# A change to a kernel

A Trainium2 kernel in Tile for eight cores. Each change is traced through the code before it is run; then its result is given, and at the end why.

## The inputs

From the reference program:

~~~python
kernel_name = 'mk_recurrent_d1_jaxref_r8_84aeb4'
~~~

The reference program's inputs, by name, type and shape, before any split over the cores:

~~~text
L0_attn_hidden_states: bfloat16 [4, 512, 512]
L0_attn_W_in: bfloat16 [2048, 512]
L0_attn_conv_w: bfloat16 [1024, 4]
L0_attn_conv_b: bfloat16 [1024]
L0_attn_Wx: bfloat16 [64, 1024]
L0_attn_dt_ln_w: bfloat16 [32]
L0_attn_b_ln_w: bfloat16 [16]
L0_attn_c_ln_w: bfloat16 [16]
L0_attn_Wdt: bfloat16 [1024, 32]
L0_attn_dt_bias: bfloat16 [1024]
L0_attn_A: bfloat16 [1024, 16]
L0_attn_D_param: bfloat16 [1024]
L0_attn_W_out: bfloat16 [512, 1024]
L0_ffn_w_gate: bfloat16 [1376, 512]
L0_ffn_w_up: bfloat16 [1376, 512]
L0_ffn_w_down: bfloat16 [512, 1376]
~~~

## The kernel

This version passes the check below.

~~~python
from concourse import mybir
import concourse.bass as bass
from concourse.libnrt import CoreAddress, get_dma_mask_from_physical
from concourse.replica_groups import logical_to_physical_core_id
AF = mybir.ActivationFunctionType
ALU = mybir.AluOpType
AX = mybir.AxisListType
BF = mybir.dt.bfloat16
F32 = mybir.dt.float32
POOL = mybir.EngineType.Pool
ACT = mybir.EngineType.Activation
G8 = [list(range(8))]
T = 512
H = 512
N = 16
R = 32
DJ = 4
IT = 6
CHUNKS = [(0, 128), (128, 256), (384, 128)]
UGS = [(0, 128), (128, 256), (384, 128)]
EXP_SET = "natural_log_exp_and_others"
SILU_SET = "silu_and_others"
def input_shard_spec():
    return {
        "L0_attn_hidden_states": (("core_a", "core_b"), None, None),
        "L0_attn_conv_w": ("hbm", None),
        "L0_attn_conv_b": ("hbm",),
        "L0_attn_Wx": (None, "hbm"),
        "L0_attn_Wdt": ("hbm", None),
        "L0_attn_dt_bias": ("hbm",),
        "L0_attn_A": ("hbm", None),
        "L0_attn_D_param": ("hbm",),
        "L0_attn_W_out": (None, "hbm"),
        "L0_ffn_w_gate": ("hbm", None),
        "L0_ffn_w_up": ("hbm", None),
        "L0_ffn_w_down": (None, "hbm"),
    }
def _route(arm, r):
    core = arm.logical - arm.logical % 8 + r
    phys = logical_to_physical_core_id(core, arm.node_id_4)
    dst = CoreAddress.from_physical(phys)
    mask = get_dma_mask_from_physical(arm.pa.phys, phys)
    return dict(pid=dst.pnc, routing_id=dst.rid, dma_engine_mask=mask)
def _incs(arm, src, dst):
    base = arm.logical - arm.logical % 8
    a = logical_to_physical_core_id(base + src, arm.node_id_4)
    b = logical_to_physical_core_id(base + dst, arm.node_id_4)
    return bin(get_dma_mask_from_physical(a, b)).count("1")
def kernel(tc, ins, outs):
    nc = tc.nc
    out = outs[0]
    g = {k.replace("L0_attn_", "").replace("L0_ffn_", ""): v for k, v in ins.items()}
    x_d = g["hidden_states"]
    NC_ = len(CHUNKS)
    with (
        tc.sbuf_pool(name="const", bufs=1) as cp,
        tc.sbuf_pool(name="work", bufs=2) as wp,
        tc.sbuf_pool(name="alias", bufs=1) as ap_,
        tc.sbuf_pool(name="hq", bufs=3) as hq,
        tc.psum_pool(name="psb", bufs=2) as psb,
        tc.psum_pool(name="psm", bufs=2) as psm,
        tc.psum_pool(name="psf", bufs=1) as psf,
        tc.psum_pool(name="psy", bufs=1) as psy,
        tc.tile_pool(name="dram", bufs=1, space=bass.MemoryType.DRAM) as dp,
        tc.manual_schedule(engines={ACT}),
    ):
        def C(shape, dt, name):
            return cp.tile(shape, dt, name=name)
        x_sb = ap_.tile([128, 4, H], BF, name="x_sb", tag="a1")
        xv = x_d[0, :, :].rearrange("(b p) h -> p b h", p=128)
        nc.scalar.dma_start(out=x_sb[:, 0, :], in_=xv[:, 0, :])
        convw_b = C([128, 4, 4], BF, "convw_b")
        nc.scalar.dma_start(out=convw_b[:], in_=g["conv_w"][:, :].rearrange("(j p) n -> p j n", p=128))
        nc.scalar.dma_start(out=x_sb[:, 1, :], in_=xv[:, 1, :])
        nc.scalar.preload_act_table_set(EXP_SET)
        nc.scalar.dma_start(out=x_sb[:, 2:4, :], in_=xv[:, 2:4, :])
        def vec4(name, w):
            t = C([128, 4, w], BF, name + "_sb")
            nc.sync.dma_start(out=t[:], in_=g[name][:, :].rearrange("(j p) n -> p j n", p=128))
            return t
        pid = nc.sync.partition_id()
        p = nc.sync.snap(pid % 2)
        wuT = ap_.tile([128, 4, 512], BF, name="wuT", tag="a2")
        wgT = C([128, 4, 512], BF, "wgT")
        wxT = C([128, 4, 64], BF, "wxT")
        woT = C([128, 4, 512], BF, "woT")
        fgT = C([128, 4, 688], BF, "fgT")
        fuT = C([128, 4, 688], BF, "fuT")
        fdT = C([128, IT, 512], BF, "fdT")
        Win = g["W_in"]
        nc.sync.dma_start_transpose(out=wuT[:], in_=Win[bass.ds(p * 512, 512), :])
        nc.sync.dma_start_transpose(out=wxT[:], in_=g["Wx"][:, :])
        rows = C([1, 512], BF, "rows")
        nc.sync.dma_start(out=rows[:], in_=g["conv_b"][:].rearrange("(o n) -> o n", o=1))
        wdt_b = vec4("Wdt", R)
        wdtT = C([33, 4, 128], BF, "wdtT")
        nc.sync.dma_start(out=wdtT[32:33, :, :], in_=g["dt_bias"][:].rearrange("(o j n) -> o j n", o=1, j=4))
        lnw = C([128, 64], BF, "lnw")
        for nm, o, w in (("dt_ln_w", 0, 32), ("b_ln_w", 32, 16), ("c_ln_w", 48, 16)):
            nc.sync.dma_start(
                out=lnw[:, o:o + w],
                in_=g[nm][:].rearrange("(o n) -> o n", o=1).to_broadcast([128, w]))
        A_b = vec4("A", N)
        D_b = C([128, 4], BF, "D_b")
        nc.sync.dma_start(out=D_b[:], in_=g["D_param"][:].rearrange("(j p) -> p j", p=128))
        xo = C([128, 4, 256], BF, "xo")
        ident = C([128, 128], BF, "ident")
        nc.gpsimd.memset(ident[:], 0.0)
        nc.gpsimd.affine_select(
            out=ident[:], in_=ident[:], compare_op=ALU.not_equal, fill=1.0, base=0,
            pattern=[[-1, 128]], channel_multiplier=1)
        eps5 = C([128, 1], F32, "eps5")
        nc.gpsimd.memset(eps5[:], 1e-5)
        mhalf = C([128, 8], F32, "mhalf")
        nc.gpsimd.memset(mhalf[:], -0.5)
        rinv = C([128, 3], F32, "rinv")
        nc.gpsimd.memset(rinv[:], 1.0 / 16)
        nc.gpsimd.memset(rinv[:, 0:1], 1.0 / 32)
        ones = C([1, 512], BF, "ones")
        nc.gpsimd.memset(ones[:], 1.0)
        uraw = C([128, 4, 3 + T], BF, "uraw")
        nc.gpsimd.memset(uraw[:, :, 0:3], 0.0)
        NA = 6
        LA = 4
        idx16 = C([128, 128, N], BF, "idx16")
        nc.gpsimd.tensor_copy(idx16[:], ident[:].rearrange("p (t o) -> p t o", o=1).to_broadcast([128, 128, N]))
        a_bufs = []
        for i in range(NA):
            t = C([128, 1024], F32, f"abuf{i}")
            tl = CHUNKS[0][1]
            nc.gpsimd.memset(t[:].rearrange("p (n t) -> p n t", t=tl)[:, :, 0:1], 0.0)
            a_bufs.append(t)
        zcol = C([128, 8], F32, "zcol")
        nc.gpsimd.memset(zcol[:], 0.0)
        gath = C([128, 8, 4, 256], BF, "gath")
        last_memset = nc.gpsimd.memset(gath[:].rearrange("p a b c -> p (a b c)").bitcast(F32), 0.0)
        cw_f = C([128, 4, 4], F32, "cw_f")
        dconv = ap_.tile([128, 4, 4, 128], BF, name="dconv", tag="a3")
        dD = C([128, 4, 128], BF, "dD")
        A_f = C([128, 4, N], F32, "A_f")
        D_f = C([128, 4], F32, "D_f")
        xnT = C([128, 4, T], BF, "xnT")
        st = C([128, 4, 6], F32, "st")
        mv = C([128, 4, 2], F32, "mv")
        rs = C([128, 4], F32, "rs")
        xn = x_sb
        u = C([128, 4, T], BF, "u")
        gs = C([128, 4, T], BF, "gs")
        fga = C([128, IT, T], BF, "fga")
        delta = C([128, 4, T], F32, "delta")
        diagB = C([128, 4, 128, N], BF, "diagB")
        duT = C([128, 4, 512], BF, "duT")
        Cbc = C([128, N, T], BF, "Cbc")
        ssm_s = C([128, 4, 64], F32, "ssm_s")
        ssm_r = C([128, 4, 64], F32, "ssm_r")
        s_r = C([128, 4, 256], BF, "s_r")
        f_r = C([128, 4, 256], BF, "f_r")
        gsil = C([128, 4, 256], BF, "gsil")
        act = fga
        p0 = C([128, 4, N], BF, "p0")
        a0 = C([128, 4, N], F32, "a0")
        ct_d = dp.tile([N, T], BF, name="ct_d")
        def ln_a(b):
            nc.vector.bn_stats(st[:, b, :], x_sb[:, b, :])
            nc.vector.bn_aggr(mv[:, b, :], st[:, b, :])
            nc.scalar.activation(rs[:, b:b + 1], mv[:, b, 1:2], AF.Ln, bias=eps5[:])
            nc.scalar.activation(rs[:, b:b + 1], rs[:, b:b + 1], AF.Exp, scale=-0.5)
        lst = {}
        def ln_x(b):
            nc.vector.tensor_scalar(
                xn[:, b, :], x_sb[:, b, :], mv[:, b, 0:1], rs[:, b:b + 1],
                ALU.subtract, ALU.mult)
        def ln_t(b):
            pt = psm.tile([128, 4, 128], BF, name="pt", tag="mm")
            for k in range(4):
                nc.tensor.transpose(pt[:, k, :], xn[:, b, k * 128:(k + 1) * 128], ident[:])
            lst[b] = pt
        def ln_e(b):
            nc.vector.tensor_copy(xnT[:, :, b * 128:(b + 1) * 128], lst[b][:])
        def u_mm(t0, tl, j0):
            w = 4 if tl == 128 else 2
            pu = psb.tile([128, w, 1024 // w], F32, name="pu", tag="pb")
            for jj in range(w):
                j = j0 + jj
                for k in range(4):
                    nc.tensor.matmul(pu[:, jj, 0:tl], wuT[:, k, j * 128:(j + 1) * 128],
                                     xnT[:, k, t0:t0 + tl], start=k == 0, stop=k == 3)
            lst["u", j0] = pu
        def u_ev(t0, tl, j0):
            w = 4 if tl == 128 else 2
            nc.vector.tensor_copy(uraw[:, j0:j0 + w, 3 + t0:3 + t0 + tl], lst["u", j0][:, :, 0:tl])
        def c_mm(t0, tl, j0):
            w = 4 if tl == 128 else 2
            pc = psb.tile([128, w, 1024 // w], F32, name="pu", tag="pb")
            for jj in range(w):
                j = j0 + jj
                for k in range(4):
                    nc.tensor.matmul(pc[:, jj, 0:tl], dconv[:, j, k, :],
                                     uraw[:, j, t0 + k:t0 + k + tl], start=k == 0, stop=False)
                nc.tensor.matmul(pc[:, jj, 0:tl], rows[0:1, j * 128:(j + 1) * 128],
                                 ones[:, 0:tl], start=False, stop=True)
            nc.scalar.activation(u[:, j0:j0 + w, t0:t0 + tl], pc[:, :, 0:tl], AF.Silu)
        fst = {}
        lazy = {}
        def fsb():
            if "f" not in lazy:
                lazy["f"] = ap_.tile([128, 2, 4, 256], BF, name="f_sb", tag="a2")
            return lazy["f"]
        def ssb():
            if "s" not in lazy:
                lazy["s"] = ap_.tile([128, 2, 4, 256], BF, name="s_sb", tag="a3")
            return lazy["s"]
        def u2_mm(t0):
            pu = psf.tile([128, 4, 128], F32, name="pu2", tag="ff")
            for j in range(4):
                for k in range(4):
                    nc.tensor.matmul(pu[:, j, :], wuT[:, k, j * 128:(j + 1) * 128],
                                     xnT[:, k, t0:t0 + 128], start=k == 0, stop=k == 3)
            fst[0] = pu
        def u2_ev(t0):
            nc.scalar.copy(uraw[:, :, 3 + t0:3 + t0 + 128], fst[0][:])
        def conv2_mm(t0):
            pc = psf.tile([128, 4, 128], F32, name="pc2", tag="ff")
            for j in range(4):
                for k in range(4):
                    nc.tensor.matmul(pc[:, j, :], dconv[:, j, k, :],
                                     uraw[:, j, t0 + k:t0 + k + 128], start=k == 0, stop=False)
                nc.tensor.matmul(pc[:, j, :], rows[0:1, j * 128:(j + 1) * 128],
                                 ones[:, 0:128], start=False, stop=True)
            fst[0] = pc
        def conv2_ev(t0):
            nc.scalar.copy(u[:, :, t0:t0 + 128], fst[0][:])
        def ssm_mm(t0, tl):
            nb = tl // 128
            pss = psf.tile([128, 4, 64], F32, name="pss", tag="ff")
            for bb in range(nb):
                for j in range(4):
                    nc.tensor.matmul(pss[:, bb, :], u[:, j, t0 + bb * 128:t0 + (bb + 1) * 128],
                                     wxT[:, j, :], start=j == 0, stop=j == 3)
            b0 = t0 // 128
            nc.vector.tensor_copy(ssm_s[:, b0:b0 + nb, :], pss[:, 0:nb, :])
        def gate_mm(j):
            pg = psf.tile([128, T], F32, name="pg", tag="ff")
            for k in range(4):
                nc.tensor.matmul(pg[:], wgT[:, k, j * 128:(j + 1) * 128], xnT[:, k, :], start=k == 0, stop=k == 3)
            fst[0] = pg
        def gate_ev(j):
            nc.scalar.copy(gs[:, j, :], fst[0][:])
        nst = {}
        def norm_a(c):
            t0, tl = CHUNKS[c]
            b0, nb = t0 // 128, tl // 128
            sm = wp.tile([128, nb, 64], F32, name="sm", tag=f"sm{nb}")
            nc.vector.tensor_add(sm[:], ssm_s[:, b0:b0 + nb, :], ssm_r[:, b0:b0 + nb, :])
            sq = wp.tile([128, nb, 64], F32, name="sq", tag=f"sq{nb}")
            nc.vector.tensor_mul(sq[:], sm[:], sm[:])
            ss = wp.tile([128, nb, 3], F32, name="ss", tag=f"ss{nb}")
            nc.vector.reduce_sum(ss[:, :, 0:1], sq[:, :, 0:32], axis=AX.X)
            nc.vector.reduce_sum(ss[:, :, 1:3], sq[:, :, 32:64].rearrange("p b (g n) -> p b g n", g=2), axis=AX.X)
            nc.vector.tensor_mul(ss[:], ss[:], rinv[:].rearrange("p (o g) -> p o g", o=1).to_broadcast([128, nb, 3]))
            nc.vector.tensor_scalar(ss[:], ss[:], 1e-6, None, ALU.add)
            rr = wp.tile([128, nb, 3], F32, name="rr", tag=f"rr{nb}")
            nc.gpsimd.tensor_tensor(rr[:].rearrange("p b g -> p (b g)"), ss[:].rearrange("p b g -> p (b g)"),
                                    mhalf[:, 0:3 * nb], ALU.pow)
            sw = wp.tile([128, nb, 64], F32, name="sw", tag=f"sw{nb}")
            nc.vector.tensor_mul(sw[:], sm[:], lnw[:].rearrange("p (o g) -> p o g", o=1).to_broadcast([128, nb, 64]))
            nbt = wp.tile([128, nb, 96], BF, name="nb", tag=f"nb{nb}")
            nc.gpsimd.memset(nbt[:, :, 32:64], 1.0)
            nc.vector.tensor_mul(nbt[:, :, 0:32], sw[:, :, 0:32], rr[:, :, 0:1].to_broadcast([128, nb, 32]))
            nc.vector.tensor_mul(nbt[:, :, 64:96].rearrange("p b (g n) -> p b g n", g=2),
                                 sw[:, :, 32:64].rearrange("p b (g n) -> p b g n", g=2),
                                 rr[:, :, 1:3].rearrange("p b (g o) -> p b g o", o=1).to_broadcast([128, nb, 2, 16]))
            ptn = psm.tile([96, nb, 128], BF, name="ptn", tag="mm")
            for bb in range(nb):
                nc.tensor.transpose(ptn[:, bb, :], nbt[:, bb, :], ident[:])
            smT = wp.tile([96, tl], BF, name="smT", tag=f"smT{nb}")
            nc.vector.tensor_copy(smT[:], ptn[:].rearrange("p b t -> p (b t)"))
            nc.sync.dma_start(out=ct_d[:, t0:t0 + tl], in_=smT[80:96, :])
            for h in range(2):
                nc.sync.dma_start(
                    out=Cbc[:, h * 8:h * 8 + 8, t0:t0 + tl],
                    in_=ct_d[h * 8:h * 8 + 8, t0:t0 + tl].rearrange("(o n) t -> o n t", o=1).to_broadcast([128, 8, tl]))
            nst[c] = (nbt, smT)
        def mk_diag(c, bb):
            t0, tl = CHUNKS[c]
            nbt, _ = nst[c]
            nc.vector.tensor_tensor(
                diagB[:, t0 // 128 + bb, :, :], idx16[:],
                nbt[:, bb, 64:80].rearrange("p (o n) -> p o n", o=1).to_broadcast([128, 128, N]),
                ALU.mult)
        zst = {}
        y2 = ap_.tile([128, 4, T], BF, name="y2", tag="a1")
        def nb_z(c, j0):
            t0, tl = CHUNKS[c]
            w = 2 if c == 0 else 512 // tl
            _, smT = nst[c]
            pz = psm.tile([128, w, tl], F32, name="pz", tag="mm")
            for jj in range(w):
                nc.tensor.matmul(pz[:, jj, :], wdtT[:, j0 + jj, :], smT[0:33, :], start=True, stop=True)
            zt = wp.tile([128, 512], F32, name="zt", tag="zt")[:, 0:w * tl].rearrange("p (w t) -> p w t", w=w)
            nc.vector.tensor_scalar(zt, pz[:], 40.0, None, ALU.min)
            zst[c, j0] = (pz, zt)
        def nb_sp(c, j0):
            pz, zt = zst[c, j0]
            nc.scalar.activation(zt, zt, AF.Exp)
            nc.scalar.activation(zt, zt, AF.Ln, bias=1.0)
        def nb_du(c, j0):
            t0, tl = CHUNKS[c]
            w = 2 if c == 0 else 512 // tl
            js = slice(j0, j0 + w)
            pz, zt = zst[c, j0]
            nc.vector.tensor_tensor(delta[:, js, t0:t0 + tl], zt, pz[:], ALU.max)
            du = wp.tile([128, 512], BF, name="du", tag="du")[:, 0:w * tl].rearrange("p (w t) -> p w t", w=w)
            nc.vector.tensor_mul(du, delta[:, js, t0:t0 + tl], u[:, js, t0:t0 + tl])
            zst[c, j0] = du
        def nb_T(c, j0):
            t0, tl = CHUNKS[c]
            w, nb = (2 if c == 0 else 512 // tl), tl // 128
            du = zst[c, j0]
            ptd = psm.tile([128, nb, w, 128], BF, name="ptd", tag="mm")
            for b2 in range(nb):
                for jj in range(w):
                    nc.tensor.transpose(ptd[:, b2, jj, :], du[:, jj, b2 * 128:(b2 + 1) * 128], ident[:])
            zst[c, j0] = ptd
        def nb_ev(c, j0):
            t0, tl = CHUNKS[c]
            b0, w, nb = t0 // 128, (2 if c == 0 else 512 // tl), tl // 128
            ptd = zst[c, j0]
            nc.scalar.copy(duT[:, b0:b0 + nb, j0 * 128:(j0 + w) * 128],
                           ptd[:].rearrange("p b j t -> p b (j t)"))
        def a0_mul(c):
            t0, tl = CHUNKS[c]
            nc.vector.tensor_tensor(a0[:], A_f[:], delta[:, :, t0:t0 + 1].to_broadcast([128, 4, N]), ALU.mult)
        def a0_exp(c):
            nc.scalar.activation(a0[:], a0[:], AF.Exp)
        lay = [CHUNKS[0][1]] * NA
        pyt = psy.tile([128, 512], F32, name="pyt")
        order = [(c, j, gr) for c, (t0, tl) in enumerate(CHUNKS) for j in range(4) for gr in range(N * tl // 1024)]
        ngrp = len(order)
        first = {c: order.index((c, 0, 0)) for c in range(NC_)}
        first[NC_] = ngrp
        pbs, hs, qs = {}, {}, {}
        def gparams(gi):
            c, j, gr = order[gi]
            t0, tl = CHUNKS[c]
            G = 1024 // tl
            return c, j, gr, t0, tl, G, gr * G
        def g_exps(gi):
            c, j, gr, t0, tl, G, n0 = gparams(gi)
            k = gi % NA
            at = a_bufs[k][:].rearrange("p (n t) -> p n t", t=tl)
            if lay[k] != tl:
                lay[k] = tl
                nc.scalar.activation(at[:, :, 0:1], zcol[:, 0:G].rearrange("p (g o) -> p g o", o=1), AF.Copy)
            for i in range(G):
                nc.scalar.activation(at[:, i, 1:tl], delta[:, j, t0 + 1:t0 + tl], AF.Exp,
                                     scale=A_f[:, j, n0 + i:n0 + i + 1])
        def g_b(gi):
            c, j, gr, t0, tl, G, n0 = gparams(gi)
            b0, nb = t0 // 128, tl // 128
            pb = psb.tile([128, G, tl], F32, name="pb", tag="pb")
            per = 512 // tl
            for np_ in range(2):
                s0 = np_ * per
                for bb in range(nb):
                    nc.tensor.matmul(
                        pb[:, s0:s0 + per, bb * 128:(bb + 1) * 128],
                        duT[:, b0 + bb, j * 128:(j + 1) * 128],
                        diagB[:, b0 + bb, :, n0 + s0:n0 + s0 + per].rearrange("p t n -> p n t"),
                        start=True, stop=True)
                if c > 0:
                    nc.tensor.matmul(pb[:, s0:s0 + per, 0], ident[:],
                                     p0[:, j, n0 + s0:n0 + s0 + per],
                                     start=False, stop=True, skip_group_check=True)
            pbs[gi] = pb
        def g_scan(gi):
            c, j, gr, t0, tl, G, n0 = gparams(gi)
            h = hq.tile([128, G, tl], BF, name="h", tag="h")
            nc.vector.tensor_tensor_scan(
                h[:].rearrange("p n t -> p (n t)"), a_bufs[gi % NA][:],
                pbs.pop(gi)[:].rearrange("p n t -> p (n t)"), 0.0, ALU.mult, ALU.add)
            hs[gi] = h
        def g_carry(gi):
            c, j, gr, t0, tl, G, n0 = gparams(gi)
            if c + 1 < NC_:
                nc.gpsimd.tensor_copy(p0[:, j, n0:n0 + G], hs[gi][:, :, tl - 1])
        def g_q(gi, eng):
            c, j, gr, t0, tl, G, n0 = gparams(gi)
            q = hq.tile([128, G, tl], BF, name="q", tag="q")
            h = hs.pop(gi)
            qs[gi] = q
            return eng.tensor_tensor(q[:], h[:], Cbc[:, n0:n0 + G, t0:t0 + tl], ALU.mult)
        def py_of(gi):
            c, j, gr, t0, tl, G, n0 = gparams(gi)
            return pyt[:, (j % 2) * 256:(j % 2) * 256 + tl]
        def g_sum(gi):
            c, j, gr, t0, tl, G, n0 = gparams(gi)
            py = py_of(gi)
            if gr == 0:
                nc.tensor.matmul(py, dD[:, j, :], u[:, j, t0:t0 + tl], start=True, stop=False)
            q = qs.pop(gi)
            for i in range(G):
                nc.tensor.matmul(py, ident[:], q[:, i, :], start=False, stop=n0 + i == N - 1)
        def g_y(gi):
            c, j, gr, t0, tl, G, n0 = gparams(gi)
            if n0 + G == N:
                ys = y2[:, j, t0:t0 + tl]
                if c == NC_ - 1:
                    nc.vector.tensor_mul(ys, py_of(gi), gs[:, j, t0:t0 + tl])
                else:
                    nc.scalar.copy(ys, py_of(gi))
        def carry(c, j):
            nc.gpsimd.tensor_tensor(p0[:, j, :], p0[:, j, :], a0[:, j, :], ALU.mult)
        def gating(c):
            t0, tl = CHUNKS[c]
            if c != NC_ - 1:
                nc.vector.tensor_mul(y2[:, :, t0:t0 + tl], y2[:, :, t0:t0 + tl], gs[:, :, t0:t0 + tl])
        ost = {}
        def op_mm(b, j0, j1):
            if j0 == 0:
                ost[b] = psm.tile([128, 512], F32, name="po", tag="mm")
            for j in range(j0, j1):
                nc.tensor.matmul(ost[b][:], y2[:, j, b * 128:(b + 1) * 128], woT[:, j, :],
                                 start=j == 0, stop=j == 3)
        def op_ev(b):
            nc.scalar.copy(ssb()[:, :, b, :], ost.pop(b)[:].rearrange("p (f h) -> p f h", f=2))
        def ffn_gate(it):
            i0 = it * 128 if it < 5 else 560
            pg = psf.tile([128, T], F32, name="fg", tag="ff")
            for k in range(4):
                nc.tensor.matmul(pg[:], fgT[:, k, i0:i0 + 128], xnT[:, k, :], start=k == 0, stop=k == 3)
            fst[0] = pg
        def ffn_gate_ev(it):
            nc.scalar.copy(fga[:, it, :], fst[0][:])
        def silus():
            nc.scalar.preload_act_table_set(SILU_SET)
            t0, tl = UGS[-1]
            nc.scalar.activation(u[:, :, t0:T], u[:, :, t0:T], AF.Silu)
            nc.scalar.activation(gs[:], gs[:], AF.Silu)
            for hh in range(2):
                s = slice(hh * 3, hh * 3 + 3)
                nc.scalar.activation(fga[:, s, :], fga[:, s, :], AF.Silu)
            nc.scalar.preload_act_table_set(EXP_SET)
        def ffn_up(it):
            i0 = it * 128 if it < 5 else 560
            pu = psf.tile([128, T], F32, name="fu", tag="ff")
            for k in range(4):
                nc.tensor.matmul(pu[:], fuT[:, k, i0:i0 + 128], xnT[:, k, :], start=k == 0, stop=k == 3)
            fst[0] = pu
        def ffn_up_ev(it):
            nc.vector.tensor_mul(act[:, it, :], fst[0][:], fga[:, it, :])
        def ffn_down(b):
            pd = psf.tile([128, 512], F32, name="pd", tag="ff")
            for it in range(IT):
                nc.tensor.matmul(pd[:], act[:, it, b * 128:(b + 1) * 128], fdT[:, it, :],
                                 start=it == 0, stop=it == IT - 1)
            fst[0] = pd
        def ffn_down_ev(b):
            nc.scalar.copy(fsb()[:, :, b, :], fst[0][:].rearrange("p (f h) -> p f h", f=2))
        def send_peer(cc, dst, src, sem):
            for arm in tc.SwitchCoreId([POOL], n=128):
                me = arm.logical % 8
                cc.remote_dma(dst, src, remote_sem=cc.sems[sem], **_route(arm, me ^ 1))
            cc.wait_inc(cc.sems[sem], 16, acquire=[dst], expected_ns=1500)
        def late_weights():
            nc.sync.dma_start_transpose(out=wgT[:], in_=Win[bass.ds(p * 512 + 1024, 512), :])
            nc.sync.dma_start_transpose(out=fgT[:], in_=g["w_gate"][:, :])
            nc.sync.dma_start_transpose(out=fuT[:], in_=g["w_up"][:, :])
            for half in range(2):
                o0 = p * 256 if half == 0 else 256 - p * 256
                nc.sync.dma_start_transpose(
                    out=fdT[:, 0:5, half * 256:(half + 1) * 256],
                    in_=g["w_down"][bass.ds(o0, 256), 0:640])
                nc.sync.dma_start_transpose(
                    out=fdT[:, 5:6, half * 256:(half + 1) * 256],
                    in_=g["w_down"][bass.ds(o0, 256), 560:688])
                nc.sync.dma_start_transpose(
                    out=woT[:, :, half * 256:(half + 1) * 256],
                    in_=g["W_out"][bass.ds(o0, 256), :])
            nc.gpsimd.memset(fdT[0:80, 5, :], 0.0)
            nc.sync.dma_start(
                out=xo[:], in_=x_d[0, :, bass.ds(p * 256, 256)].rearrange("(b p) h -> p b h", p=128))
        def pin(ins, behind):
            tc.add_manual_dep(ins, behind.ins.name, mybir.DependencyInfo(
                mybir.DependencyClass.NoSync, mybir.DependencyReason.DATA), reason="order")
        def dconv_v(j):
            for k in range(4):
                nc.vector.tensor_scalar(dconv[:, j, k, :], ident[:], cw_f[:, j, k:k + 1], None, ALU.mult)
        b1, b2 = UGS[0][1] // 128, UGS[-1][0] // 128
        early = tc.manual_schedule(engines={mybir.EngineType.PE, mybir.EngineType.DVE})
        early.__enter__()
        warm = psf.tile([128, 512], F32, name="warm", tag="ff")
        for i in range(52):
            nc.tensor.matmul(warm[:, 0:128], ident[:], ident[:], start=True, stop=True)
        ln_a(0)
        nc.vector.tensor_copy(cw_f[:], convw_b[:])
        dconv_v(0)
        for k in range(4):
            nc.scalar.mul(dconv[:, 3, k, :], ident[:], cw_f[:, 3, k:k + 1])
        ln_x(0)
        ln_t(0)
        dconv_v(1)
        ln_e(0)
        ln_a(1)
        u_mm(*UGS[0], 0)
        dconv_v(2)
        ln_x(1)
        ln_t(1)
        ln_a(2)
        u_ev(*UGS[0], 0)
        ln_e(1)
        ln_x(2)
        ln_a(3)
        nc.scalar.preload_act_table_set(SILU_SET)
        with tc.collective(replica_groups=G8, alternate_barrier_sems=True, shared_outs=[ssm_r[:]], sems=2) as cc:
            pin(cc.barrier_signals[0], last_memset)
            c_mm(*UGS[0], 0)
            ln_t(2)
            ln_e(2)
            ln_x(3)
            ssm_mm(*UGS[0])
            send_peer(cc, ssm_r[:, 0:b1, :], ssm_s[:, 0:b1, :], 0)
            u_mm(*UGS[1], 0)
            u_ev(*UGS[1], 0)
            u_mm(*UGS[1], 2)
            u_ev(*UGS[1], 2)
            ln_t(3)
            ln_e(3)
            ptw = psm.tile([128, 4, 128], BF, name="ptw", tag="mm")
            for j in range(4):
                nc.tensor.transpose(ptw[0:32, j, :], wdt_b[:, j, :], ident[:])
            nc.vector.tensor_copy(wdtT[0:32, :, :], ptw[0:32, :, :])
            nc.vector.tensor_copy(A_f[:], A_b[:])
            c_mm(*UGS[1], 0)
            norm_a(0)
            nb_z(0, 0)
            nb_z(0, 2)
            c_mm(*UGS[1], 2)
            nc.scalar.preload_act_table_set(EXP_SET)
            ssm_mm(*UGS[1])
            send_peer(cc, ssm_r[:, b1:b2, :], ssm_s[:, b1:b2, :], 1)
        late_weights()
        for j0 in (0, 2):
            nb_sp(0, j0)
        for j0 in (0, 2):
            nb_du(0, j0)
            nb_T(0, j0)
            nb_ev(0, j0)
            if j0 == 0:
                mk_diag(0, 0)
        nc.vector.tensor_copy(D_f[:], D_b[:])
        for j in range(4):
            nc.vector.tensor_scalar(dD[:, j, :], ident[:], D_f[:, j:j + 1], None, ALU.mult)
        early.__exit__(None, None, None)
        pre, post = {}, {}
        def P(i, f, *a):
            pre.setdefault(i, []).append((f, a))
        def Q(i, f, *a):
            post.setdefault(i, []).append((f, a))
        def run(d, i):
            for f, a in d.pop(i, []):
                f(*a)
        def slot(i, g_end=ngrp):
            run(pre, i)
            if 0 <= i - 2 < ngrp:
                g_sum(i - 2)
            if 0 <= i - 3 < ngrp:
                g_y(i - 3)
            if i + 1 < ngrp:
                g_b(i + 1)
            if i + LA < ngrp:
                g_exps(i + LA)
            if i < ngrp:
                g_scan(i)
            r = None
            if 0 <= i - 1 < ngrp:
                g_carry(i - 1)
                r = g_q(i - 1, nc.gpsimd)
            run(post, i)
            return r
        t2 = UGS[-1][0]
        for a_, i in ((0, 0), (2, 1)):
            Q(i, nb_z, 1, a_)
            P(i + 1, nb_sp, 1, a_)
            Q(i + 1 + (a_ > 0), nb_du, 1, a_)
            Q(i + 2 + (a_ > 0), nb_T, 1, a_)
            P(i + 3 + (a_ > 0), nb_ev, 1, a_)
        Q(3, a0_mul, 1)
        P(5, a0_exp, 1)
        Q(4, mk_diag, 1, 0)
        Q(5, mk_diag, 1, 1)
        Q(2, u2_mm, t2)
        P(3, u2_ev, t2)
        Q(3, conv2_mm, t2)
        P(4, conv2_ev, t2)
        for j in range(4):
            Q(4 + j, gate_mm, j)
            P(5 + j, gate_ev, j)
        for it in range(IT):
            Q(8 + it, ffn_gate, it)
            P(9 + it, ffn_gate_ev, it)
        S2 = 14
        P(S2, silus)
        Q(S2 + 1, ssm_mm, *UGS[-1])
        for it in range(IT):
            Q(S2 + 1 + it, ffn_up, it)
            Q(S2 + 2 + it, ffn_up_ev, it)
        for b in range(4):
            Q(S2 + 8 + b, ffn_down, b)
            P(S2 + 9 + b, ffn_down_ev, b)
        Q(first[1] - 2, carry, 1, 0)
        man = tc.manual_schedule(engines={POOL, mybir.EngineType.PE, mybir.EngineType.DVE})
        with man:
            g_b(0)
            for gi in range(LA):
                g_exps(gi)
            norm_a(1)
            for gi in range(7):
                slot(gi)
            lastq = slot(7)
            with tc.collective(replica_groups=G8, alternate_barrier_sems=True, shared_outs=[s_r[:], f_r[:], gath[:], ssm_r[:, 3:4, :]], sems=2 + 2 * NC_) as cc:
                def f_exchange():
                    send_peer(cc, f_r[:], fsb()[:, 1, :, :], 0)
                def f_sum():
                    nc.vector.tensor_add(gsil[:], fsb()[:, 0, :, :], f_r[:])
                def f_silu():
                    nc.scalar.preload_act_table_set(SILU_SET)
                    nc.scalar.activation(gsil[:], gsil[:], AF.Silu)
                def s_send(c):
                    t0, tl = CHUNKS[c]
                    bs = slice(t0 // 128, (t0 + tl) // 128)
                    send_peer(cc, s_r[:, bs, :], ssb()[:, 1, bs, :], 2 + c)
                def comb(c):
                    t0, tl = CHUNKS[c]
                    bs = slice(t0 // 128, (t0 + tl) // 128)
                    nbk = tl // 128
                    t1 = wp.tile([128, nbk, 256], BF, name="t1", tag=f"t1{nbk}")
                    nc.vector.tensor_add(t1[:], ssb()[:, 0, bs, :], s_r[:, bs, :])
                    nc.vector.tensor_mul(t1[:], t1[:], gsil[:, bs, :])
                    nc.vector.tensor_add(gath[:, 0, bs, :], t1[:], xo[:, bs, :])
                def gsend(c):
                    t0, tl = CHUNKS[c]
                    bs = slice(t0 // 128, (t0 + tl) // 128)
                    for arm in tc.SwitchCoreId([POOL], n=128):
                        me = arm.logical % 8
                        if me != 0:
                            cc.remote_dma(gath[:, me, bs, :],
                                          gath[:, 0, bs, :], remote_sem=cc.sems[2 + NC_ + c], **_route(arm, 0))
                        else:
                            n = sum(_incs(arm, r, 0) for r in range(1, 8))
                            cc.wait_inc(cc.sems[2 + NC_ + c], n, acquire=[gath[:, 1:8, bs, :]], expected_ns=3000)
                    ov = out[:, t0:t0 + tl, :].rearrange("b (k p) (f h) -> p b f k h", p=128, f=2)
                    if tl == 128:
                        for h in range(4):
                            (nc.scalar if c == NC_ - 1 and h % 2 else nc.sync).dma_start(
                                out=out[h, t0:t0 + 128, :].rearrange("p (f h) -> p f h", f=2),
                                in_=gath[:, 2 * h:2 * h + 2, t0 // 128, :])
                    else:
                        for r in range(8):
                            nc.sync.dma_start(out=ov[:, r // 2, r % 2, :, :], in_=gath[:, r, bs, :])
                def ssm_last():
                    send_peer(cc, ssm_r[:, 3:4, :], ssm_s[:, 3:4, :], 1)
                Q(S2 + 2, ssm_last)
                Q(S2 + 4, norm_a, 2)
                Q(S2 + 4, mk_diag, 2, 0)
                Q(S2 + 4, nb_z, 2, 0)
                P(S2 + 5, nb_sp, 2, 0)
                Q(S2 + 5, nb_du, 2, 0)
                Q(S2 + 5, a0_mul, 2)
                Q(S2 + 6, nb_T, 2, 0)
                P(S2 + 7, nb_ev, 2, 0)
                P(S2 + 7, a0_exp, 2)
                for c in range(1, NC_):
                    gpj = N * CHUNKS[c][1] // 1024
                    for j in range(4):
                        if first[c] + j * gpj - 2 >= 8:
                            Q(first[c] + j * gpj - 2, carry, c, j)
                Q(S2 + 2, gating, 0)
                Q(S2 + 3, op_mm, 0, 0, 4)
                P(S2 + 4, op_ev, 0)
                Q(S2 + 5, s_send, 0)
                Q(S2 + 12, f_exchange)
                Q(S2 + 13, f_sum)
                P(S2 + 15, f_silu)
                e1 = first[2]
                Q(e1 + 2, gating, 1)
                Q(e1 + 3, op_mm, 1, 0, 4)
                P(e1 + 4, op_ev, 1)
                Q(e1 + 4, op_mm, 2, 0, 4)
                P(e1 + 5, op_ev, 2)
                Q(e1 + 5, s_send, 1)
                Q(e1 + 6, comb, 1)
                Q(e1 + 7, gsend, 1)
                Q(S2 + 15, comb, 0)
                Q(S2 + 16, gsend, 0)
                for gi in range(8, ngrp):
                    slot(gi)
                g_q(ngrp - 1, nc.vector)
                g_y(ngrp - 3)
                op_mm(3, 0, 3)
                g_sum(ngrp - 2)
                g_sum(ngrp - 1)
                g_y(ngrp - 1)
                op_mm(3, 3, 4)
                op_ev(3)
                s_send(2)
                comb(2)
                gsend(2)
~~~

## The check

Each version is built for the chip and then run in the instruction-level simulator with its race detector on. The run must end, and the outputs must be finite and agree with the reference within bounds. A version can fail by a data race, a semaphore race, a deadlock, NaN or inf, wrong values, a read of memory that it has not written, or a refusal by the build. The simulator fills memory that was never written with NaN and refuses most reads of bytes that still belong to an earlier tile. Tile gives a tile its slot at its first write; tiles of one tag take their slots in the order in which the code first writes them, while other ready work may be reordered; a deadlock over slots is found when the kernel is built. The race detector takes semaphore waits and drains, with what follows from them, as order. Queue order serves between TensorE's matmuls and transposes, except in the row-tile case below; on another engine it does not order a compute instruction's write after an earlier compute instruction's read, whatever the distance. It also counts as data races, when nothing orders them, two engines on one PSUM bank and 32-partition quadrant, reads included; two matmuls from different row tiles of one tiling mode into one bank and quadrant; and two Pool instructions in which different Q7 cores both read or both write the same 16 partitions, the cores being counted from each operand's start partition. A wait on an engine's compute instruction covers its earlier compute instructions. Most reads of SBUF or PSUM bytes last written under another tensor's name are refused, padding included.

## Change 1, to the kernel above

~~~diff
--- before.py
+++ after.py
@@ -72,8 +72,9 @@
         convw_b = C([128, 4, 4], BF, "convw_b")
         nc.scalar.dma_start(out=convw_b[:], in_=g["conv_w"][:, :].rearrange("(j p) n -> p j n", p=128))
         nc.scalar.dma_start(out=x_sb[:, 1, :], in_=xv[:, 1, :])
+        nc.scalar.dma_start(out=x_sb[:, 2, :], in_=xv[:, 2, :])
         nc.scalar.preload_act_table_set(EXP_SET)
-        nc.scalar.dma_start(out=x_sb[:, 2:4, :], in_=xv[:, 2:4, :])
+        nc.scalar.dma_start(out=x_sb[:, 3, :], in_=xv[:, 3, :])
         def vec4(name, w):
             t = C([128, 4, w], BF, name + "_sb")
             nc.sync.dma_start(out=t[:], in_=g[name][:, :].rearrange("(j p) n -> p j n", p=128))
@@ -160,9 +161,13 @@
         p0 = C([128, 4, N], BF, "p0")
         a0 = C([128, 4, N], F32, "a0")
         ct_d = dp.tile([N, T], BF, name="ct_d")
-        def ln_a(b):
+        def ln_a(b, act=True):
             nc.vector.bn_stats(st[:, b, :], x_sb[:, b, :])
             nc.vector.bn_aggr(mv[:, b, :], st[:, b, :])
+            if not act:
+                nc.vector.tensor_scalar(rs[:, b:b + 1], mv[:, b, 1:2], 1e-5, None, ALU.add)
+                nc.gpsimd.tensor_tensor(rs[:, b:b + 1], rs[:, b:b + 1], mhalf[:, 0:1], ALU.pow)
+                return
             nc.scalar.activation(rs[:, b:b + 1], mv[:, b, 1:2], AF.Ln, bias=eps5[:])
             nc.scalar.activation(rs[:, b:b + 1], rs[:, b:b + 1], AF.Exp, scale=-0.5)
         lst = {}
@@ -175,8 +180,8 @@
             for k in range(4):
                 nc.tensor.transpose(pt[:, k, :], xn[:, b, k * 128:(k + 1) * 128], ident[:])
             lst[b] = pt
-        def ln_e(b):
-            nc.vector.tensor_copy(xnT[:, :, b * 128:(b + 1) * 128], lst[b][:])
+        def ln_e(b, act=False):
+            (nc.scalar.copy if act else nc.vector.tensor_copy)(xnT[:, :, b * 128:(b + 1) * 128], lst[b][:])
         def u_mm(t0, tl, j0):
             w = 4 if tl == 128 else 2
             pu = psb.tile([128, w, 1024 // w], F32, name="pu", tag="pb")
@@ -376,6 +381,14 @@
         def g_scan(gi):
             c, j, gr, t0, tl, G, n0 = gparams(gi)
             h = hq.tile([128, G, tl], BF, name="h", tag="h")
+            if gi == 0:
+                pb, hg = pbs.pop(gi), G // 2
+                for hh in range(2):
+                    nc.vector.tensor_tensor_scan(
+                        h[:, hh * hg:hh * hg + hg, :].rearrange("p n t -> p (n t)"), a_bufs[0][:, hh * 512:hh * 512 + 512],
+                        pb[:, hh * hg:hh * hg + hg, :].rearrange("p n t -> p (n t)"), 0.0, ALU.mult, ALU.add)
+                hs[gi] = h
+                return
             nc.vector.tensor_tensor_scan(
                 h[:].rearrange("p n t -> p (n t)"), a_bufs[gi % NA][:],
                 pbs.pop(gi)[:].rearrange("p n t -> p (n t)"), 0.0, ALU.mult, ALU.add)
@@ -490,64 +503,70 @@
         early = tc.manual_schedule(engines={mybir.EngineType.PE, mybir.EngineType.DVE})
         early.__enter__()
         warm = psf.tile([128, 512], F32, name="warm", tag="ff")
-        for i in range(52):
-            nc.tensor.matmul(warm[:, 0:128], ident[:], ident[:], start=True, stop=True)
+        def warmup(n):
+            for i in range(n):
+                nc.tensor.matmul(warm[:, 0:128], ident[:], ident[:], start=True, stop=True)
+        def dconv_a(j):
+            for k in range(4):
+                nc.scalar.mul(dconv[:, j, k, :], ident[:], cw_f[:, j, k:k + 1])
+        warmup(42)
         ln_a(0)
         nc.vector.tensor_copy(cw_f[:], convw_b[:])
-        dconv_v(0)
-        for k in range(4):
-            nc.scalar.mul(dconv[:, 3, k, :], ident[:], cw_f[:, 3, k:k + 1])
         ln_x(0)
         ln_t(0)
+        dconv_a(3)
+        ln_a(1)
+        ln_e(0)
+        dconv_v(0)
+        ln_x(1)
+        warmup(6)
+        ln_t(1)
+        ln_e(1, True)
+        ln_a(2)
+        ln_x(2)
+        ln_t(2)
         dconv_v(1)
-        ln_e(0)
-        ln_a(1)
+        dconv_a(2)
+        warmup(4)
         u_mm(*UGS[0], 0)
-        dconv_v(2)
-        ln_x(1)
-        ln_t(1)
-        ln_a(2)
+        ln_e(2, True)
         u_ev(*UGS[0], 0)
-        ln_e(1)
-        ln_x(2)
-        ln_a(3)
         nc.scalar.preload_act_table_set(SILU_SET)
         with tc.collective(replica_groups=G8, alternate_barrier_sems=True, shared_outs=[ssm_r[:]], sems=2) as cc:
             pin(cc.barrier_signals[0], last_memset)
+            u_mm(*UGS[1], 0)
             c_mm(*UGS[0], 0)
-            ln_t(2)
-            ln_e(2)
-            ln_x(3)
+            u_ev(*UGS[1], 0)
+            u_mm(*UGS[1], 2)
             ssm_mm(*UGS[0])
             send_peer(cc, ssm_r[:, 0:b1, :], ssm_s[:, 0:b1, :], 0)
-            u_mm(*UGS[1], 0)
-            u_ev(*UGS[1], 0)
-            u_mm(*UGS[1], 2)
             u_ev(*UGS[1], 2)
-            ln_t(3)
-            ln_e(3)
             ptw = psm.tile([128, 4, 128], BF, name="ptw", tag="mm")
             for j in range(4):
                 nc.tensor.transpose(ptw[0:32, j, :], wdt_b[:, j, :], ident[:])
             nc.vector.tensor_copy(wdtT[0:32, :, :], ptw[0:32, :, :])
+            c_mm(*UGS[1], 0)
+            ln_a(3, False)
             nc.vector.tensor_copy(A_f[:], A_b[:])
-            c_mm(*UGS[1], 0)
-            norm_a(0)
-            nb_z(0, 0)
-            nb_z(0, 2)
             c_mm(*UGS[1], 2)
             nc.scalar.preload_act_table_set(EXP_SET)
             ssm_mm(*UGS[1])
             send_peer(cc, ssm_r[:, b1:b2, :], ssm_s[:, b1:b2, :], 1)
+            norm_a(0)
+            nb_z(0, 0)
+            nb_z(0, 2)
+            mk_diag(0, 0)
         late_weights()
         for j0 in (0, 2):
             nb_sp(0, j0)
-        for j0 in (0, 2):
-            nb_du(0, j0)
-            nb_T(0, j0)
-            nb_ev(0, j0)
-            if j0 == 0:
-                mk_diag(0, 0)
+        nb_du(0, 0)
+        nb_T(0, 0)
+        nb_ev(0, 0)
+        nb_du(0, 2)
+        nb_T(0, 2)
+        ln_x(3)
+        ln_t(3)
+        ln_e(3)
         nc.vector.tensor_copy(D_f[:], D_b[:])
         for j in range(4):
             nc.vector.tensor_scalar(dD[:, j, :], ident[:], D_f[:, j:j + 1], None, ALU.mult)
@@ -612,7 +631,9 @@
         man = tc.manual_schedule(engines={POOL, mybir.EngineType.PE, mybir.EngineType.DVE})
         with man:
             g_b(0)
-            for gi in range(LA):
+            g_exps(0)
+            nb_ev(0, 2)
+            for gi in range(1, LA):
                 g_exps(gi)
             norm_a(1)
             for gi in range(7):
~~~

### Trace

1. Hunks in order.
(a) The `x_sb[:, 2:4, :]` load becomes two loads, one before and one after `preload_act_table_set(EXP_SET)`.
(b) `ln_a` gains `act=False`: a DVE add and a Pool `ALU.pow` on `rs[:, b:b+1]` with `mhalf[:, 0:1]`.
(c) `ln_e` may run as `nc.scalar.copy`.
(d) `g_scan(0)` becomes two half scans over `h`, `a_bufs[0]` and `pb`.
(e) The early region is reordered: 42+6+4 warm matmuls, `dconv_a` for j=3 and j=2, block 3's LayerNorm moved late, `u_mm(*UGS[1], 0)` ahead of `c_mm(*UGS[0], 0)`, `norm_a(0)`/`nb_z`/`mk_diag` after the second `send_peer`. Tags touched: `mm` (2 slots), `pb` (2 slots of two banks), `ff` (1 slot).
(f) `nb_ev(0, 2)` moves after `g_b(0)` and `g_exps(0)`.

2. Loads. Blocks 0, 1, 2 and 3 are each loaded once from `xv[:, b, :]`, [128, 512] on both sides. Every `ln_a(b)` follows its load in program order. No block is left unwritten.

3. `ln_a(3, False)`. Is every operand written and legal? `mv[:, 3, 1:2]` comes from `bn_aggr` just above; the DVE add writes `rs[:, 3:4]`; Pool reads that and `mhalf[:, 0:1]`, which the memset to -0.5 filled. All are fp32 in SBUF, so the Trainium skill's PSUM bar on GpSimd does not apply. The Pool operation is in place with every operand starting at partition 0, so each core reads and writes only its own partitions. The value is (var+1e-5)^-0.5, the same function as the Ln/Exp pair. `ln_x(3)` reads `rs` later through the same tile, so Tile adds the DVE→Pool→DVE waits. Activation tables matter here: this call sits after `preload_act_table_set(SILU_SET)`, and this branch issues no ScalarE Ln or Exp.

4. Activation tables for the rest. `ln_a(0)`, `(1)` and `(2)` are all traced before the SILU preload, and ACT is manually ordered. `c_mm` Silu calls for UGS[0], (UGS[1], 0) and (UGS[1], 2) lie between the SILU preload and the EXP preload. `nb_sp` follows the EXP preload. Scalar copies and multiplies are in every set. No function meets the wrong set.

5. `dconv` coverage. `dconv_a(3)`, `dconv_v(0)`, `dconv_v(1)`, `dconv_a(2)` give j = 3, 0, 1, 2, and all follow `nc.vector.tensor_copy(cw_f[:], convw_b[:])`. The first reader, `c_mm(*UGS[0], 0)`, comes later. All 16 slices are written.

6. Tag `mm`, by hand. Writes: pt0, pt1, pt2, ptw, ptn, pz(0,0), pz(0,2), ptd(0,0), ptd(0,2), pt3, then ptn of `norm_a(1)`.
- pt2 needs pt0 free: `ln_e(0)` is before `ln_t(2)`.
- ptw needs pt1 free: `ln_e(1, True)` on ACT is earlier.
- ptn needs pt2 free: `ln_e(2, True)` is earlier.
- pz(0,0) needs ptw copied; pz(0,2) needs ptn copied to `smT`. Both precede.
- ptd(0,0) needs pz(0,0) read by `nb_du(0, 0)`, which precedes `nb_T(0, 0)`.
- ptd(0,2) needs pz(0,2) read by `nb_du(0, 2)`, directly before.
- pt3 needs ptd(0,0) read by `nb_ev(0, 0)`, which precedes.
- The next ptn needs ptd(0,2) read by the moved `nb_ev(0, 2)` or pt3 read by `ln_e(3)`; both are traced before `norm_a(1)`.
Every release comes from an instruction earlier in program order, so in-order PE, DVE and ACT queues make no cycle here.

7. Tag `pb`. Writes: u(UGS0), u(UGS1,0), c(UGS0), u(UGS1,2), c(UGS1,0), c(UGS1,2), then `g_b(0)`. c(UGS0) needs `u_ev(*UGS[0], 0)`, traced before the collective. u(UGS1,2) needs `u_ev(*UGS[1], 0)`, traced one line above. c(UGS1,0) needs the Silu of c(UGS0); c(UGS1,2) needs `u_ev(*UGS[1], 2)`, traced before. Is `lst["u", 0]` overwritten before its reader? `u_ev(*UGS[0], 0)` uses it before `u_mm(*UGS[1], 0)` replaces it. The reordering is consistent.

8. Tag `ff`. `warm` is written in three bursts, the last before `u_mm(*UGS[0], 0)`. The next `ff` tile is `pss`, in the later `ssm_mm(*UGS[0])`. The single slot passes on after all 52 matmuls.

9. Data for the moved matmuls. `u_mm(*UGS[1], 0)` reads `xnT` columns 128..383, blocks 1 and 2, written by `ln_e(1, True)` and `ln_e(2, True)` above it. `c_mm(*UGS[1], 0)` reads `uraw` up to index 3+383, from both evacuations of j=0,1. `c_mm(*UGS[0], 0)` reads indices 0..130, the zero pad and block 0. Block 3's first reader is `u2_mm(384)` in slot 2, after `ln_e(3)`. The ACT copies read bf16 PSUM at aligned addresses and write SBUF, which the Trainium skill's PSUM page permits; their bank waits come from Tile's per-tensor tracking.

10. Alias tag `a1`. `x_sb` now lives until `ln_t(3)`. `y2` takes the slot at its first write, `nc.scalar.copy(ys, ...)` in `g_y`, whose first productive call is for gi=1 in slot 4. `ln_t(3)` is traced well before that, so no stale read of `x_sb` arises.

11. Collective. The two sends keep sems 0 and 1 with a wait of 16 each, and sources `ssm_s[:, 0:1]` and `[:, 1:3]` written by the preceding `ssm_mm`. `norm_a(0)` reads `ssm_r[:, 0:1]`, acquired by the first wait, and now runs later but still inside the block. Could Pool stall a cycle? Its order is send 0, the pow of block 3, send 1, then norm_a's pow and memset. The block 3 pow depends only on DVE work and the `mhalf` memset, both traced earlier; DVE's `norm_a(0)` add depends on the first receive. If Tile shifts the pow past the second send, nothing before that send needs it, since `ln_x(3)` is later. Peers run the same program, so the exchange is symmetric.

12. `nb_z(0, ·)` reads `wdtT`, whose rows 0..31 come from `ptw` and row 32 from DMA, and `smT` from `norm_a(0)`. `mk_diag(0, 0)` reads `nst[0]`, set there too. All are ahead.

13. `nb_ev(0, 2)` later. It fills `duT[:, 0, 256:512]`. `g_b(0)` reads columns 0:128, already filled by `nb_ev(0, 0)`. Group gi has j = gi//2 in chunk 0, so the first reader of column 256 is `g_b(4)`, issued in slot 3. `zst[0, 2]` still holds its ptd, since chunk 1 uses keys (1, ·). `g_exps(0)` reads `delta` for j=0 and `A_f`, both written. No read precedes its write.

14. Split scan. For gi=0, tl=128, G=8, hg=4: half 0 covers n 0..3 and columns 0:512; half 1 covers n 4..7 and columns 512:1024. Does half 1 lose state from half 0? `a_bufs[0]` is zero at every t=0, column 512 included, so the carried state would be multiplied by zero anyway; starting at 0.0 gives the same result. `pbs.pop(0)` happens once, `hs[0]` is set, and both halves of `h` are written before `g_q(0)`.

15. Weighing. No fault was found in slots, tables, data order or values. The riskiest new access is the late `nb_ev(0, 2)`, with its PSUM slot and `duT` columns; its place before `norm_a(1)` and before `g_b(4)` closes it. Next is the block 3 pow on Pool inside the collective, closed by tracked `rs` dependencies. Some risk remains in how the builder orders unpinned Pool work. The forecast is a pass.

Verdict before the run: it passes the check (chance of passing: 84 in 100).

### Result

The version passed the check.

## Why change 1 passed

A near version deadlocked:

~~~text
concourse.bass_interp.DeadlockException: Deadlock detected!
Tile pt_734 (needed by I-735, InstMatmult from kernel.py::181) is waiting for a slot of tag 'mm' of pool 'psm' (bufs=2); all of that tag's slots are held by pz_722, pz_727.
If the tiles on a line above must be live at the same time, raise bufs= for their tag or give some of them another tag.
Core 0, ins I-736, InstMatmult from kernel.py::181 deadlocked waiting for instruction I-735, InstMatmult from kernel.py::181 to start in instruction I-736
Core 0, ins I-737, InstMatmult from kernel.py::181 deadlocked waiting for instruction I-735, InstMatmult from kernel.py::181 to start in instruction I-737
[cut]
~~~

From that version to this one:

~~~diff
--- before.py
+++ after.py
@@ -557,7 +557,4 @@
             nb_z(0, 2)
             mk_diag(0, 0)
-            ln_x(3)
-            ln_t(3)
-            ln_e(3)
         late_weights()
         for j0 in (0, 2):
@@ -568,4 +565,7 @@
         nb_du(0, 2)
         nb_T(0, 2)
+        ln_x(3)
+        ln_t(3)
+        ln_e(3)
         nc.vector.tensor_copy(D_f[:], D_b[:])
         for j in range(4):
~~~

The tightest place is tag `mm`, with two slots of pool `psm`. After `nb_z(0, 0)` and `nb_z(0, 2)` both slots hold `pz` tiles, and each is released only when `nb_du(0, 0)` or `nb_du(0, 2)` reads its `pz`. The `early` block fixes the order of PE and DVE to the written order.

Here `ln_t(3)` is written after `nb_du`, `nb_T` and `nb_ev(0, 0)`. So `ptd` of `nb_T(0, 0)` takes the slot that `nb_du(0, 0)` frees, `ptd` of `nb_T(0, 2)` takes the one that `nb_du(0, 2)` frees, and `pt` of block 3 takes the one that `nb_ev(0, 0)` frees on ACT. Every release stands before the write that needs it.

The near version put `ln_x(3)`, `ln_t(3)` and `ln_e(3)` straight after `mk_diag(0, 0)`, before any `nb_du`. Its message says so: `pt_734` waits for a slot of `mm`, held by `pz_722` and `pz_727`. `ln_e(3)` stands ahead of `nb_du` on DVE and needs that `pt`, while `nb_du` must run before `pt` gets a slot. That is a cycle, found in the build, so nothing reached a chip. The slot rule comes from the message, the order from the code.

The trace in hindsight. Step 6 decided it: its list of `mm` tiles puts pt3 after ptd(0,2), names `nb_ev(0, 0)` as the release that pt3 needs, and so covers the very place where the near version stops. Recounts agree: 42+6+4 gives 52 matmuls; `g_y` first writes `y2` for gi=1 in slot 4; `g_b(4)`, issued in slot 3, is the first reader of `duT` column 256. Step 11 rested partly on an assumed Pool order, which the early block does not pin. The pass settles that doubt for the simulator, and the late `nb_ev(0, 2)` likewise.

To carry over. When a change moves a tile's first write among engines held to written order, list that tag's holders at that point and check that the instruction releasing a slot is written before it, not behind a consumer of the new tile.
